# Rebalancing of ScalarE, VectorE and TensorE work across the projection, routing, shared-expert and final-accumulation phases of the fused linear-attention and MoE kernel

A Trainium2 kernel in raw Bass, reviewed for correctness before it was run.

## The reference

~~~python
import numpy as np
import jax
import jax.numpy as jnp
def _softmax(x, axis=-1):
    return jax.nn.softmax(x, axis=axis)
def _gelu(x):
    return jax.nn.gelu(x, approximate=True)
def _silu(x):
    return jax.nn.silu(x)
def _sigmoid(x):
    return jax.nn.sigmoid(x)
def _layernorm(x, axis=-1, eps=1e-05):
    m = jnp.mean(x, axis=axis, keepdims=True)
    v = jnp.var(x, axis=axis, keepdims=True)
    return (x - m) / jnp.sqrt(v + eps)
def _scatter_add(tgt, idx, src, axis=0):
    return tgt.at[idx].add(src)
def _segment_sum(src, seg, n):
    return jax.ops.segment_sum(src, seg, n)
kernel_name = 'mk_prb_d1_jaxref_r8_d4958e'
def setup_inputs(seed: int=0):
    np.random.seed(seed)
    _w = jnp.asarray
    def _L0_attn_setup():
        import jax, jax.numpy as jnp
        import numpy as np
        H = 16
        EPS_DEN = 1e-06
        def _decay_scan(x, decay, init):
            xT = jnp.moveaxis(x, 2, 0)
            def step(s, xt):
                s = decay * s + xt
                return (s, s)
            _, ys = jax.lax.scan(step, init, xT)
            return jnp.moveaxis(ys, 0, 2)
        def _phi(z):
            return jax.nn.elu(z) + 1.0
        def _reference_tuple_inner(x, w_qkv, w_out, decay_param):
            B, T, Hid = x.shape
            D = Hid // H
            qkv = x @ w_qkv
            q, k, v = jnp.split(qkv, 3, axis=-1)
            def to_bhtd(t):
                return t.reshape(B, T, H, D).transpose(0, 2, 1, 3)
            q = _phi(to_bhtd(q))
            k = _phi(to_bhtd(k))
            v = to_bhtd(v)
            decay = jax.nn.sigmoid(decay_param).reshape(1, H, 1)
            init = jnp.zeros((B, H, D), dtype=x.dtype)
            running_kv = _decay_scan(k * v, decay, init)
            running_ksum = _decay_scan(k, decay, init)
            den = jnp.clip(jnp.sum(q * running_ksum, axis=-1, keepdims=True), EPS_DEN, None)
            out = q * running_kv / den
            out = out.transpose(0, 2, 1, 3).reshape(B, T, Hid) @ w_out
            new_kv = running_kv[:, :, -1, :]
            new_ksum = running_ksum[:, :, -1, :]
            return (out, new_kv, new_ksum)
        key = jax.random.key(seed)
        k1, k2, k3 = jax.random.split(key, 3)
        x = jax.random.normal(k1, (2, 512, 256), dtype=jnp.float32)
        w_qkv = jax.random.normal(k2, (256, 768), dtype=jnp.float32) * 0.02
        w_out = jax.random.normal(k3, (256, 256), dtype=jnp.float32) * 0.02
        decay_param = jnp.full((H,), 0.95, dtype=jnp.float32)
        return {'x': x, 'w_qkv': w_qkv, 'w_out': w_out, 'decay_param': decay_param}
    _L0_attn_in = _L0_attn_setup()
    def _L0_ffn_setup():
        import jax, jax.numpy as jnp
        import numpy as np
        B, S, D, F, E, K = (2, 256, 256, 512, 8, 1)
        def _silu_mul(gu):
            g, u = jnp.split(gu, 2, axis=-1)
            return jax.nn.silu(g) * u
        def _moe_forward(hidden_states, router_w, w_gate_up, w_down, shared_gate_up, shared_down, top_k=K):
            b, s, d = hidden_states.shape
            x = hidden_states.reshape(-1, d)
            router_logits = x @ router_w.T
            topk_vals, topk_ids = jax.lax.top_k(router_logits, top_k)
            gate = jax.nn.sigmoid(topk_vals.astype(jnp.float32)).astype(x.dtype)
            xs = (x[:, None, :] * gate[:, :, None]).reshape(-1, d)
            ids_flat = topk_ids.reshape(-1)
            n_experts = w_gate_up.shape[0]
            def body(acc, inp):
                wg, wd, e = inp
                h = _silu_mul(xs @ wg)
                o = h @ wd
                mask = (ids_flat == e)[:, None]
                return (acc + jnp.where(mask, o, jnp.zeros((), o.dtype)), None)
            acc0 = jnp.zeros_like(xs)
            routed, _ = jax.lax.scan(body, acc0, (w_gate_up, w_down, jnp.arange(n_experts)))
            routed = routed.reshape(-1, top_k, d).sum(1)
            shared = _silu_mul(x @ shared_gate_up) @ shared_down
            return (routed + shared).reshape(b, s, d)
        key = jax.random.key(seed)
        ks = jax.random.split(key, 6)
        scale = 0.02
        return {'hidden_states': jax.random.normal(ks[0], (B, S, D), jnp.float32), 'router_w': jax.random.normal(ks[1], (E, D), jnp.float32) * scale, 'w_gate_up': jax.random.normal(ks[2], (E, D, 2 * F), jnp.float32) * scale, 'w_down': jax.random.normal(ks[3], (E, F, D), jnp.float32) * scale, 'shared_gate_up': jax.random.normal(ks[4], (D, 2 * F), jnp.float32) * scale, 'shared_down': jax.random.normal(ks[5], (F, D), jnp.float32) * scale}
    _L0_ffn_in = _L0_ffn_setup()
    _d = {'L0_attn_x': _L0_attn_in['x'], 'L0_attn_w_qkv': _L0_attn_in['w_qkv'], 'L0_attn_w_out': _L0_attn_in['w_out'], 'L0_attn_decay_param': _L0_attn_in['decay_param'], 'L0_ffn_router_w': _L0_ffn_in['router_w'], 'L0_ffn_w_gate_up': _L0_ffn_in['w_gate_up'], 'L0_ffn_w_down': _L0_ffn_in['w_down'], 'L0_ffn_shared_gate_up': _L0_ffn_in['shared_gate_up'], 'L0_ffn_shared_down': _L0_ffn_in['shared_down']}
    _x0 = _d['L0_attn_x']
    _d['L0_attn_x'] = jax.random.normal(jax.random.fold_in(jax.random.key(seed), 1), (1, 1024, 256), dtype=_x0.dtype)
    del _x0
    return _d
def reference(L0_attn_x, L0_attn_w_qkv, L0_attn_w_out, L0_attn_decay_param, L0_ffn_router_w, L0_ffn_w_gate_up, L0_ffn_w_down, L0_ffn_shared_gate_up, L0_ffn_shared_down):
    def _L0_attn_ref(x, w_qkv, w_out, decay_param):
        import jax, jax.numpy as jnp
        import numpy as np
        H = 16
        EPS_DEN = 1e-06
        def _decay_scan(x, decay, init):
            xT = jnp.moveaxis(x, 2, 0)
            def step(s, xt):
                s = decay * s + xt
                return (s, s)
            _, ys = jax.lax.scan(step, init, xT)
            return jnp.moveaxis(ys, 0, 2)
        def _phi(z):
            return jax.nn.elu(z) + 1.0
        def _reference_tuple_inner(x, w_qkv, w_out, decay_param):
            B, T, Hid = x.shape
            D = Hid // H
            qkv = x @ w_qkv
            q, k, v = jnp.split(qkv, 3, axis=-1)
            def to_bhtd(t):
                return t.reshape(B, T, H, D).transpose(0, 2, 1, 3)
            q = _phi(to_bhtd(q))
            k = _phi(to_bhtd(k))
            v = to_bhtd(v)
            decay = jax.nn.sigmoid(decay_param).reshape(1, H, 1)
            init = jnp.zeros((B, H, D), dtype=x.dtype)
            running_kv = _decay_scan(k * v, decay, init)
            running_ksum = _decay_scan(k, decay, init)
            den = jnp.clip(jnp.sum(q * running_ksum, axis=-1, keepdims=True), EPS_DEN, None)
            out = q * running_kv / den
            out = out.transpose(0, 2, 1, 3).reshape(B, T, Hid) @ w_out
            new_kv = running_kv[:, :, -1, :]
            new_ksum = running_ksum[:, :, -1, :]
            return (out, new_kv, new_ksum)
        return _reference_tuple_inner(x, w_qkv, w_out, decay_param)[0]
    def _L0_ffn_ref(hidden_states, router_w, w_gate_up, w_down, shared_gate_up, shared_down):
        import jax, jax.numpy as jnp
        import numpy as np
        B, S, D, F, E, K = (2, 256, 256, 512, 8, 1)
        def _silu_mul(gu):
            g, u = jnp.split(gu, 2, axis=-1)
            return jax.nn.silu(g) * u
        def _moe_forward(hidden_states, router_w, w_gate_up, w_down, shared_gate_up, shared_down, top_k=K):
            b, s, d = hidden_states.shape
            x = hidden_states.reshape(-1, d)
            router_logits = x @ router_w.T
            topk_vals, topk_ids = jax.lax.top_k(router_logits, top_k)
            gate = jax.nn.sigmoid(topk_vals.astype(jnp.float32)).astype(x.dtype)
            xs = (x[:, None, :] * gate[:, :, None]).reshape(-1, d)
            ids_flat = topk_ids.reshape(-1)
            n_experts = w_gate_up.shape[0]
            def body(acc, inp):
                wg, wd, e = inp
                h = _silu_mul(xs @ wg)
                o = h @ wd
                mask = (ids_flat == e)[:, None]
                return (acc + jnp.where(mask, o, jnp.zeros((), o.dtype)), None)
            acc0 = jnp.zeros_like(xs)
            routed, _ = jax.lax.scan(body, acc0, (w_gate_up, w_down, jnp.arange(n_experts)))
            routed = routed.reshape(-1, top_k, d).sum(1)
            shared = _silu_mul(x @ shared_gate_up) @ shared_down
            return (routed + shared).reshape(b, s, d)
        return _moe_forward(hidden_states, router_w, w_gate_up, w_down, shared_gate_up, shared_down)
    x = L0_attn_x
    xn = _layernorm(x, axis=-1)
    x = x + _L0_attn_ref(xn, L0_attn_w_qkv, L0_attn_w_out, L0_attn_decay_param) + _L0_ffn_ref(xn, L0_ffn_router_w, L0_ffn_w_gate_up, L0_ffn_w_down, L0_ffn_shared_gate_up, L0_ffn_shared_down)
    return x
_drawn_inputs = setup_inputs
def setup_inputs(seed=0):
    import zlib
    import numpy as np
    out = dict(_drawn_inputs(seed))
    spreads = {'L0_attn_decay_param': (0.949999988079071, 0.6)}
    factors = {'L0_attn_w_qkv': 23.297,
     'L0_attn_w_out': 23.071,
     'L0_ffn_router_w': 6.562,
     'L0_ffn_w_gate_up': 6.115,
     'L0_ffn_w_down': 6.098,
     'L0_ffn_shared_gate_up': 8.0,
     'L0_ffn_shared_down': 8.0}
    for name, (base, spread) in spreads.items():
        noise = np.random.default_rng([zlib.crc32(name.encode()), seed]).standard_normal(out[name].shape)
        drawn = base * np.exp(spread * noise) if base else spread * noise
        out[name] = jnp.asarray(drawn.astype(out[name].dtype))
    for name, factor in factors.items():
        out[name] = (out[name] * factor).astype(out[name].dtype)
    return out
~~~

## The kernel before

This version passed the check below.

Parts that the change does not touch are left out, as marked.

~~~python
from contextlib import ExitStack
import concourse.bass as bass
from concourse import mybir
ALU = mybir.AluOpType
ACT = mybir.ActivationFunctionType
AX = mybir.AxisListType
F32 = mybir.dt.float32
F32R = mybir.dt.float32r
BF16 = mybir.dt.bfloat16
I32 = mybir.dt.int32
P = 128
HEADS = 16
EPS_LN = 1e-5
EPS_DEN = 1e-6
SLOTS = 144
HS = SLOTS // 2
WARM = 16
def build(nc, x, w_qkv, w_out, decay_param, router_w, w_gate_up, w_down, shared_gate_up, shared_down, out):
    _, T, D = x.shape
    E, _, F2 = w_gate_up.shape
    F = F2 // 2
    NT = T // P
    KC = D // P
    FC = F // P
    NH = T // 512
    TH = NT // NH
    HC = HEADS // KC
    HD = D // HEADS
    TILES = (T + E * (SLOTS - 1)) // SLOTS
    STEPS = (T - 1) // SLOTS
    ROWS = (TILES + 2) * SLOTS
    x_rows = x.rearrange("a (i p) d -> p (a i) d", p=P)
    out_rows = out.rearrange("a (i p) d -> p (a i) d", p=P)
    sorted_rows = nc.dram_tensor("sorted_rows", (ROWS, D), F32, kind="Internal").ap()
    rden_rows = nc.dram_tensor("rden_rows", (NT * HEADS, P), F32, kind="Internal").ap()
    with ExitStack() as ctx:
        def sb(name, shape, dt):
            return ctx.enter_context(nc.sbuf_tensor(name, shape, dt))
        def sem(name):
            return ctx.enter_context(nc.semaphore(name))
# ... lines 41 to 51 left out
        ZK = 16
        ZW = ROWS * D // P // ZK
# ... lines 54 to 63 left out
        shift = sb("shift", [P, NT], F32)
        xT_hi = sb("xT_hi", [P, KC, T], F32R)
        xT_lo = sb("xT_lo", [P, KC, T], F32R)
        router = sb("router", [E, D], F32)
# ... lines 68 to 100 left out
        kv_sb = sb("kv_sb", [P, 512], F32)
        q_sb = sb("q_sb", [P, KC, T], F32)
        ksum = sb("ksum", [P, KC, T], F32)
        kvsum = sb("kvsum", [P, KC, T], F32)
        den = sb("den", [P, NT * HEADS], F32)
        rden = sb("rden", [P, NT * HEADS], F32)
# ... lines 107 to 111 left out
        sgu_lo = sb("sgu_lo", [P, KC, F2], F32R)
        sdn = sb("sdn", [P, FC, D], F32)
        hT_hi = [sb(f"hT_hi{n}", [P, FC, 512], F32R) for n in range(NH)]
        hT_lo = [sb(f"hT_lo{n}", [P, FC, 512], F32R) for n in range(NH)]
        gu = [sb(f"gu{p}", [P, KC, F2], F32) for p in range(2)]
        dn = [sb(f"dn{p}", [P, FC, D], F32) for p in range(2)]
        yT = sb("yT", [P, KC, SLOTS], F32)
        yrow = sb("yrow", [HS, 2, D], F32)
        early = wqkv[:, :, :].rearrange("p c n -> p (c n)")
        xg = early[0:HS, 0:2 * D].rearrange("p (j d) -> p j d", j=2)
        xgT = k_sb[:, 0:KC * SLOTS].rearrange("p (c s) -> p c s", c=KC)
        hr = early[:, 2 * D:2 * D + FC * SLOTS].rearrange("p (f s) -> p f s", f=FC)
        second_hi = wqkv_hi[:, :, :].rearrange("p c n -> p (c n)")
        second_lo = wqkv_lo[:, :, :].rearrange("p c n -> p (c n)")
        sdn_hi = second_hi[:, 0:FC * D].rearrange("p (f d) -> p f d", f=FC)
        sdn_lo = second_lo[:, 0:FC * D].rearrange("p (f d) -> p f d", f=FC)
        wout_hi = second_hi[:, FC * D:(FC + KC) * D].rearrange("p (c d) -> p c d", c=KC)
        wout_lo = second_lo[:, FC * D:(FC + KC) * D].rearrange("p (c d) -> p c d", c=KC)
        h_sb = sgu[:, 0, :].rearrange("p (b t) -> p b t", b=2)
        act_sb = rz
        silu_sb = [early[:, 2 * D:].rearrange("p (b t) -> p b t", b=2), rz]
        rspread = ksum
        y_tok = q_sb[:, :, :].rearrange("p c (j d) -> p (c j) d", d=D)
        ps = ctx.enter_context(nc.psum_tensor("ps", [P, 8, 512], F32))
        ROUTE = 6
        logit_ps = ps[:, ROUTE, 0:NT * 2 * E].rearrange("p (i h e) -> p h e i", h=2, e=E)
        rank_ps = ps[:, ROUTE, 128:128 + NT * E]
        count_ps = ps[:, ROUTE, 192:192 + NT * E]
        s_x = [sem(f"s_x{n}") for n in range(2 * NH)]
        s_router = sem("s_router")
        s_dec = sem("s_dec")
# ... lines 143 to 154 left out
        s_xna = sem("s_xna")
        s_xT = sem("s_xT")
        s_rT = sem("s_rT")
        s_rhi = sem("s_rhi")
        s_rlo = sem("s_rlo")
        s_xhi = sem("s_xhi")
        s_xlo = sem("s_xlo")
        s_logit = sem("s_logit")
# ... lines 163 to 166 left out
        s_slot = sem("s_slot")
        s_plan = sem("s_plan")
        s_xs = sem("s_xs")
        s_scatter = sem("s_scatter")
# ... lines 171 to 180 left out
        s_qmin = sem("s_qmin")
        s_qk = sem("s_qk")
        s_den = sem("s_den")
        s_rden = sem("s_rden")
        s_rdT = sem("s_rdT")
# ... lines 186 to 212 left out
        s_gather = sem("s_gather")
        s_acc = sem("s_acc")
        s_sum = sem("s_sum")
        s_fin = sem("s_fin")
        s_out = sem("s_out")
        s_dve = sem("s_dve")
        block = ctx.enter_context(nc.Block())
        gu_dram = w_gate_up.rearrange("e (c p) n -> e p c n", p=P)
        dn_dram = w_down.rearrange("e (c p) n -> e p c n", p=P)
        gate_bank = [(4, 0)[f % 2] for f in range(FC)] + [(2, 0)[f % 2] for f in range(FC)]
        def three(o, w_hi, w_lo, m_hi, m_lo, start, stop):
            nc.tensor.matmul(o, w_hi, m_hi, start=start, stop=False)
            nc.tensor.matmul(o, w_hi, m_lo, start=False, stop=False)
            return nc.tensor.matmul(o, w_lo, m_hi, start=False, stop=stop)
        @block.sync
        def _(sp):
            for n in range(2 * NH):
                two = slice(2 * n, 2 * n + 2)
                sp.dma_start(x_sb[:, two, :], x_rows[:, two, :]).then_inc(s_x[n], 16)
            sp.dma_start(router[:, :], router_w).then_inc(s_router, 16)
            sp.dma_start(dec_in[:, :], decay_param.rearrange("(h o) -> h o", o=1)).then_inc(s_dec, 16)
# ... lines 234 to 258 left out
            for i in range(NT):
                sp.wait_ge(s_fin, i + 1)
                sp.dma_start(out_rows[:, i, :], x_sb[:, i, :]).then_inc(s_out, 16)
            sp.wait_ge(s_out, 16 * NT)
        @block.gpsimd
        def _(pool):
            def pool_q(a):
# ... lines 266 to 268 left out
                pool.wait_ge(s_qmin, a)
                pool.tensor_tensor(q_sb[:, c, n * 512:(n + 1) * 512], ez[:, 1, :], rz[:, 1, :], ALU.add).then_inc(s_q, 1)
            pool.memset(zeros[:, :], 0.0).then_inc(s_const, 1)
            pool.memset(ident[:, :], 0.0).then_inc(s_const, 1)
# ... lines 273 to 300 left out
            for k, j in enumerate((1, 2, 0)):
                if k == 0:
                    pool.wait_ge(s_whk, 1)
                else:
                    pool.wait_ge(s_whi, k)
                cols = slice(j * D, (j + 1) * D)
                pool.tensor_tensor(wqkv_lo[:, :, cols], wqkv[:, :, cols], wqkv_hi[:, :, cols].bitcast(F32), ALU.subtract).then_inc(s_wlo, 1)
            for k in range(4):
                pool.wait_ge(s_shi, k + 1)
                c, cols = k // 2, slice((k % 2) * F, (k % 2 + 1) * F)
                pool.tensor_tensor(sgu_lo[:, c, cols], sgu[:, c, cols], sgu_hi[:, c, cols].bitcast(F32), ALU.subtract).then_inc(s_slo, 1)
            pool.wait_ge(s_zero, 16)
            pool.wait_ge(s_yrow, 1)
# ... lines 314 to 324 left out
            pool.dma_start(xg, sorted_rows[SLOTS:2 * SLOTS, :].rearrange("(j p) d -> p j d", p=HS)).then_inc(s_xg, 16)
            pool.wait_ge(s_plan, 1)
            total = pool.value_load(plan[0:1, E - 1:E], min_val=E, max_val=TILES)
            with pool.Fori(0, total) as t:
# ... lines 329 to 337 left out
            for i in range(NT):
                pool.indirect_dma_start(y_tok[:, i, :], None, sorted_rows,
                                        bass.IndirectOffsetOnAxis(ap=slot_row[:, i:i + 1], axis=0)).then_inc(s_gather, 16)
            pool.wait_ge(s_gather, 16 * NT)
            pool.wait_ge(s_xg, 16 * total + 16)
        @block.scalar
        def _(act):
            A = nc.scalar.activation
            def norm(n):
                act.wait_ge(s_rstd, n + 1)
                for i in (n * TH + 2, n * TH + 3):
                    A(xn[:, i, :], x_sb[:, i, :], ACT.Identity, scale=rstd[:, i:i + 1], bias=shift[:, i:i + 1]).then_inc(s_xna, 1)
            act.wait_ge(s_ve, 1)
            A(sd[:, 0:TH], ve[:, 0:TH], ACT.Sqrt).then_inc(s_sd, 1)
            norm(0)
            act.wait_ge(s_rT, 1)
            A(rT[:, :, 0, :], ps[:, 7, 0:KC * E].rearrange("p (c e) -> p c e", e=E), ACT.Copy).then_inc(s_rhi, 1)
            act.wait_ge(s_xT, TH)
            for c in range(KC):
                A(xT_hi[:, c, 0:512], ps[:, 4 + c, :], ACT.Copy).then_inc(s_xhi, 1)
            act.wait_ge(s_wqkv, 16)
            for j in (2, 0):
                A(wqkv_hi[:, :, j * D:(j + 1) * D], wqkv[:, :, j * D:(j + 1) * D], ACT.Copy).then_inc(s_whi, 1)
            act.wait_ge(s_ve, 2)
            A(sd[:, TH:NT], ve[:, TH:NT], ACT.Sqrt).then_inc(s_sd, 1)
            norm(1)
            act.wait_ge(s_dec, 16)
            A(dec_e[:, :], dec_in[:, :], ACT.Exp, scale=-1.0).then_inc(s_dece, 1)
            def scale_tokens(tiles):
                act.wait_ge(s_xT, NT)
                act.wait_ge(s_slot, 1)
                for i in tiles:
                    A(xn[:, i, :], xn[:, i, :], ACT.Identity, scale=gate[:, i:i + 1]).then_inc(s_xs, 1)
            for a in range(2 * NH):
                if a == 2:
                    act.wait_ge(s_top, 1)
                    A(gexp[:, :], top[:, :], ACT.Exp, scale=-1.0).then_inc(s_gexp, 1)
                if a == 3:
                    scale_tokens(range(3))
                for j, t in ((0, 3 * a), (1, 3 * a + 2)):
                    act.wait_ge(s_qkv, t + 1)
                    if a >= 1:
                        act.wait_ge((s_kv, s_q)[j], a)
                    A(ez[:, j, :], ps[:, t % 4, :], ACT.Exp)
                    A(rz[:, j, :], ps[:, t % 4, :], ACT.Relu).then_inc(s_er, 1)
                    if t == 3 * 3:
                        scale_tokens(range(3, NT))
                if a == 0:
                    act.wait_ge(s_sgu, 16)
                    for c in range(KC):
                        for h in range(2):
                            A(sgu_hi[:, c, h * F:(h + 1) * F], sgu[:, c, h * F:(h + 1) * F], ACT.Copy).then_inc(s_shi, 1)
            def sorted_copy(done):
                act.wait_ge(s_xgT, done)
                A(xgT, ps[:, 4, 0:KC * SLOTS].rearrange("p (c s) -> p c s", c=KC), ACT.Copy).then_inc(s_xgc, 1)
            def shared_silu(n):
                for f in range(FC + 1):
                    k = n * FC + f
                    if f < FC:
                        act.wait_ge(s_sg, 2 * k + 1)
                        if k >= 2:
                            act.wait_ge(s_sh, k - 1)
                        A(silu_sb[n][:, k % 2, :], ps[:, gate_bank[k], :], ACT.Silu).then_inc(s_ss, 1)
                    if n == 0 and f == FC:
                        act.wait_ge(s_rdT, 1)
                        A(rdT[:, :], ps[:, 7, 0:P], ACT.Copy).then_inc(s_rdTc, 1)
                        sorted_copy(1)
                    if f >= 1:
                        act.wait_ge(s_sh, k)
                        A(hT_hi[n][:, f - 1, :], h_sb[:, (k - 1) % 2, :], ACT.Copy).then_inc(s_shh, 1)
            act.wait_ge(s_wlo, 3)
            shared_silu(0)
            act.wait_ge(s_sdn, 16)
            A(sdn_hi, sdn[:, :, :], ACT.Copy).then_inc(s_phi, 1)
            act.wait_ge(s_wout, 16)
            A(wout_hi, wout[:, :, :], ACT.Copy).then_inc(s_phi, 1)
            act.wait_ge(s_q, 2 * NH)
            act.wait_ge(s_plan, 1)
            total = act.value_load(plan[0:1, E - 1:E], min_val=E, max_val=TILES)
            with act.Fori(0, total) as t:
                for h in range(2):
                    act.wait_ge(s_gup, 2 * t + (h + 1))
                    A(act_sb[:, h, 0:2 * SLOTS], ps[:, 2 * h, 0:2 * SLOTS], ACT.Silu).then_inc(s_silu, 1)
                sorted_copy(t + 2)
                act.wait_ge(s_down, t + 1)
                A(yT[:, :, :], ps[:, 5:7, 0:SLOTS], ACT.Copy).then_inc(s_yT, 1)
            for c in range(KC):
                act.wait_ge(s_att, c + 1)
                A(att_hi[:, c, :], kvsum[:, c, :], ACT.Copy).then_inc(s_atth, 1)
            shared_silu(1)
        @block.vector
        def _(dve):
# ... lines 430 to 434 left out
            V = nc.vector
            def statistics(i):
                if i % 2 == 0:
                    dve.wait_ge(s_x[i // 2], 16)
                return V.bn_stats(bn[:, i, :], x_sb[:, i, :])
            def variances(n):
                for i in range(n * TH, (n + 1) * TH):
                    ins = V.bn_aggr(mv[:, i, :], bn[:, i, :])
                link(ins)
                h = slice(n * TH, (n + 1) * TH)
                V.tensor_scalar(ve[:, h], mv[:, h, 1], EPS_LN, None, ALU.add).then_inc(s_ve, 1)
            def normalise(n):
                h = slice(n * TH, (n + 1) * TH)
                dve.wait_ge(s_sd, n + 1)
                link(V.reciprocal(rs[:, h], sd[:, h]))
                link(V.tensor_tensor(rt[:, h], rs[:, h], rs[:, h], ALU.mult))
                link(V.tensor_tensor(rt[:, h], rt[:, h], ve[:, h], ALU.mult))
                link(V.tensor_scalar(rt[:, h], rt[:, h], -0.5, 1.5, ALU.mult, ALU.add))
                link(V.tensor_tensor(rstd[:, h], rs[:, h], rt[:, h], ALU.mult))
                V.scalar_tensor_tensor(shift[:, h], mv[:, h, 0], -1.0, rstd[:, h], ALU.mult, ALU.mult).then_inc(s_rstd, 1)
                for i in (n * TH, n * TH + 1):
                    V.tensor_scalar(xn[:, i, :], x_sb[:, i, :], mv[:, i, 0:1], rstd[:, i:i + 1], ALU.subtract, ALU.mult).then_inc(s_xn, 1)
            def x_lo(n):
                cols = slice(n * 512, (n + 1) * 512)
                if n:
                    dve.wait_ge(s_xT, NT)
                    for c in range(KC):
                        V.tensor_copy(xT_hi[:, c, cols], ps[:, 4 + c, :]).then_inc(s_xhi, 1)
                for c in range(KC):
                    dve.wait_ge(s_xhi, 2 * n + c + 1)
                    V.tensor_tensor(xT_lo[:, c, cols], ps[:, 4 + c, :], xT_hi[:, c, cols].bitcast(F32), ALU.subtract).then_inc(s_xlo, 1)
            em_b = em[:, :].unsqueeze(2).broadcast_to([P, E, NT])
            flat = "p e i -> p (e i)"
            def choose():
                dve.wait_ge(s_logit, 1)
                link(V.tensor_copy(low_logits[:, :, :], logit_ps[:, 1, :, :]))
                link(V.tensor_tensor(logits[:, :, :], low_logits[:, :, :], logit_ps[:, 0, :, :], ALU.add))
                V.tensor_reduce(top[:, :], logits[:, :, :].rearrange("p e i -> p i e"), AX.X, ALU.max).then_inc(s_top, 1)
                dve.wait_ge(s_top, 1)
                link(V.tensor_tensor(is_top[:, :, :], logits[:, :, :], top[:, :].unsqueeze(1).broadcast_to([P, E, NT]), ALU.is_equal))
                dve.wait_ge(s_const, 18)
                link(V.tensor_tensor(cand[:, :, :], is_top[:, :, :], em_b, ALU.mult))
                link(V.tensor_reduce(first[:, :], cand[:, :, :].rearrange("p e i -> p i e"), AX.X, ALU.min))
                V.tensor_tensor(chosen[:, :, :], em_b, first[:, :].unsqueeze(1).broadcast_to([P, E, NT]), ALU.is_equal).then_inc(s_chosen, 1)
            def place():
                dve.wait_ge(s_rank, 1)
                link(V.tensor_tensor_scan(upto[:, :, :].rearrange(flat), restart[:, :, :].rearrange(flat), count_ps, 0.0, ALU.mult, ALU.add))
                link(V.tensor_tensor(pos[:, :, :].rearrange(flat), upto[:, :, :].rearrange(flat), count_ps, ALU.subtract))
                link(V.tensor_tensor(pos[:, :, :].rearrange(flat), pos[:, :, :].rearrange(flat), rank_ps, ALU.add))
                link(V.tensor_tensor(over[:, :, :], upto[:, :, NT - 1:NT].broadcast_to([P, E, STEPS]), steps[:, :, :], ALU.is_gt))
                link(V.tensor_reduce(tiles_of[:, :], over[:, :, :], AX.X, ALU.add))
                link(V.tensor_scalar(tiles_one[:, :], tiles_of[:, :], 1.0, None, ALU.add))
                link(V.tensor_tensor_scan(tiles_upto[:, :], ones8[:, :], tiles_one[:, :], 0.0, ALU.mult, ALU.add))
                link(V.tensor_tensor(base[:, :], tiles_upto[:, :], tiles_one[:, :], ALU.subtract))
                link(V.scalar_tensor_tensor(pos[:, :, :], base[:, :].unsqueeze(2).broadcast_to([P, E, NT]), float(SLOTS), pos[:, :, :], ALU.mult, ALU.add))
                link(V.tensor_tensor(pos[:, :, :], pos[:, :, :], chosen[:, :, :], ALU.mult))
                link(V.tensor_reduce(slot[:, :], pos[:, :, :].rearrange("p e i -> p i e"), AX.X, ALU.add))
                dve.wait_ge(s_gexp, 1)
                link(V.tensor_scalar(gone[:, :], gexp[:, :], 1.0, None, ALU.add))
                V.reciprocal(gate[:, :], gone[:, :])
                V.tensor_scalar(slot_row[:, :], slot[:, :], float(SLOTS), None, ALU.add).then_inc(s_slot, 1)
                V.tensor_copy(plan[:, :], tiles_upto[0:1, :]).then_inc(s_plan, 1)
            for i in range(TH):
                ins = statistics(i)
            link(ins)
# ... lines 500 to 504 left out
            V.tensor_tensor(rT[:, :, 1, :], ps[:, 7, 0:KC * E].rearrange("p (c e) -> p c e", e=E),
                            rT[:, :, 0, :].bitcast(F32), ALU.subtract).then_inc(s_rlo, 1)
            statistics(TH)
            statistics(TH + 1)
            x_lo(0)
            statistics(TH + 2)
            link(statistics(TH + 3))
            variances(1)
            normalise(1)
            dve.wait_ge(s_dece, 1)
            link(V.tensor_scalar(dec_1[:, :], dec_e[:, :], 1.0, None, ALU.add))
            V.reciprocal(dec_h[:, :], dec_1[:, :]).then_inc(s_dech, 1)
            x_lo(1)
            for a in range(2 * NH):
                if a == 2:
                    choose()
                n, c = a // 2, a % 2
                cols = slice(n * 512, (n + 1) * 512)
                rate = decay[:, c:c + 1].broadcast_to([P, 512])
                dve.wait_ge(s_er, 2 * a + 1)
                link(V.scalar_tensor_tensor(k_sb[:, :], ez[:, 0, :], 1.0, rz[:, 0, :], ALU.min, ALU.add))
                dve.wait_ge(s_qkv, 3 * a + 2)
                V.tensor_tensor(kv_sb[:, :], k_sb[:, :], ps[:, (3 * a + 1) % 4, :], ALU.mult).then_inc(s_kv, 1)
                if a == 0:
                    dve.wait_ge(s_decp, 1)
                    link(V.tensor_copy(decay[:, :], ps[:, 7, 64:64 + KC]))
                if a == 2:
                    place()
                V.tensor_tensor_scan(ksum[:, c, cols], rate, k_sb[:, :], ksum[:, c, n * 512 - 1:n * 512] if n else 0.0, ALU.mult, ALU.add)
                dve.wait_ge(s_kv, a + 1)
                link(V.tensor_tensor_scan(kvsum[:, c, cols], rate, kv_sb[:, :], kvsum[:, c, n * 512 - 1:n * 512] if n else 0.0, ALU.mult, ALU.add))
                if a in (0, 2 * NH - 1):
                    dve.wait_ge(s_er, 2 * a + 2)
                    V.scalar_tensor_tensor(q_sb[:, c, cols], ez[:, 1, :], 1.0, rz[:, 1, :], ALU.min, ALU.add).then_inc(s_q, 1)
            def shared_hidden(n, f):
                k = n * FC + f
                if f < FC:
                    dve.wait_ge(s_ss, k + 1)
                    dve.wait_ge(s_sg, 2 * k + 2)
                    if k >= 2:
                        dve.wait_ge(s_shl, k - 1)
                    V.tensor_tensor(h_sb[:, k % 2, :], silu_sb[n][:, k % 2, :], ps[:, gate_bank[k] + 1, :], ALU.mult).then_inc(s_sh, 1)
                if f >= 1:
                    dve.wait_ge(s_shh, k)
                    V.tensor_tensor(hT_lo[n][:, f - 1, :], h_sb[:, (k - 1) % 2, :], hT_hi[n][:, f - 1, :].bitcast(F32), ALU.subtract).then_inc(s_shl, 1)
            dve.wait_ge(s_slo, 4)
            dve.wait_ge(s_q, 2 * NH)
            shared_hidden(0, 0)
            for c in range(KC):
                V.tensor_tensor(ksum[:, c, :], q_sb[:, c, :], ksum[:, c, :], ALU.mult).then_inc(s_qk, 1)
            for f in range(1, FC):
                shared_hidden(0, f)
                if f <= KC:
                    link(V.tensor_tensor(kvsum[:, f - 1, :], q_sb[:, f - 1, :], kvsum[:, f - 1, :], ALU.mult))
            dve.wait_ge(s_den, 1)
            link(V.tensor_scalar(den[:, :], ps[:, ROUTE, 0:NT * HEADS], EPS_DEN, None, ALU.max))
            V.reciprocal(rden[:, :], den[:, :]).then_inc(s_rden, 1)
            shared_hidden(0, FC)
            dve.wait_ge(s_phi, 2)
            V.tensor_tensor(sdn_lo, sdn[:, :, :], sdn_hi.bitcast(F32), ALU.subtract).then_inc(s_plo, 1)
            V.tensor_tensor(wout_lo, wout[:, :, :], wout_hi.bitcast(F32), ALU.subtract).then_inc(s_plo, 1)
            def rows_copy(t):
                dve.wait_ge(s_yback, t + 1)
                dve.wait_ge(s_ystore, 16 * t + 16)
                V.tensor_copy(yrow[:, :, :].rearrange("p j d -> p (j d)"), ps[0:HS, 7, :]).then_inc(s_yrow, 1)
            dve.wait_ge(s_plan, 1)
            total = dve.value_load(plan[0:1, E - 1:E], min_val=E, max_val=TILES)
            with dve.Fori(0, total) as t:
                for h in range(2):
                    dve.wait_ge(s_silu, 2 * t + (h + 1))
                    V.tensor_tensor(hr[:, 2 * h:2 * h + 2, :].rearrange("p f s -> p (f s)"), act_sb[:, h, 0:2 * SLOTS],
                                    ps[:, 2 * h + 1, 0:2 * SLOTS], ALU.mult).then_inc(s_hr, 1)
                    if h == 0:
                        rows_copy(t)
            rows_copy(total)
            dve.wait_ge(s_spread, 16 * HEADS)
            for c in range(KC):
                V.tensor_tensor(kvsum[:, c, :], kvsum[:, c, :], rspread[:, c, :], ALU.mult).then_inc(s_att, 1)
            for f in range(FC + 1):
                shared_hidden(1, f)
                if f < KC:
                    dve.wait_ge(s_atth, f + 1)
                    V.tensor_tensor(att_lo[:, f, :], kvsum[:, f, :], att_hi[:, f, :].bitcast(F32), ALU.subtract).then_inc(s_attl, 1)
            dve.wait_ge(s_gather, 16 * NT)
            for i in range(NT):
                V.tensor_tensor(x_sb[:, i, :], x_sb[:, i, :], y_tok[:, i, :], ALU.add).then_inc(s_sum, 1)
            for i in range(NT):
                dve.wait_ge(s_acc, i + 1)
                dve.wait_ge(s_sum, i + 1)
                V.tensor_tensor(x_sb[:, i, :], x_sb[:, i, :], ps[:, 4 + i % TH, 0:D], ALU.add).then_inc(s_fin, 1)
        @block.tensor
        def _(pe):
            mm = nc.tensor.matmul
            tr = nc.tensor.transpose
            def transpose_tokens(n):
                for j in range(TH):
                    i = n * TH + j
                    if j < 2:
                        pe.wait_ge(s_xn, 2 * n + j + 1)
                    else:
                        pe.wait_ge(s_xna, 2 * n + j - 1)
                    if n and j == 0:
                        pe.wait_ge(s_xlo, 2)
                    for c in range(KC):
                        ins = tr(ps[:, 4 + c, j * P:(j + 1) * P], xn[:, i, c * P:(c + 1) * P], ident[:, :])
                    ins.then_inc(s_xT, 1)
            def router_logits(n):
                pe.wait_ge(s_rlo, 1)
                pe.wait_ge(s_xlo, 2 * n + 2)
                for i in range(n * TH, (n + 1) * TH):
                    cols = slice(i * P, (i + 1) * P)
                    both = ps[:, ROUTE, i * 2 * E:(i + 1) * 2 * E]
                    mm(both, xT_hi[:, 0, cols], rT[:, 0, :, :].rearrange("p h e -> p (h e)"), start=True, stop=False)
                    for c in range(KC):
                        mm(both[:, 0:E], xT_lo[:, c, cols], rT[:, c, 0, :], start=False, stop=False, skip_group_check=True)
                    ins = mm(both, xT_hi[:, 1, cols], rT[:, 1, :, :].rearrange("p h e -> p (h e)"), start=False, stop=True)
                if n:
                    ins.then_inc(s_logit, 1)
            def ranks():
# ... lines 624 to 626 left out
                mm(count_ps, ones[:, :], pick, start=True, stop=True).then_inc(s_rank, 1)
            def qkv_tile(t):
                a, j = t // 3, (1, 2, 0)[t % 3]
                n, c = a // 2, a % 2
                if t == 0:
                    pe.wait_ge(s_whk, 1)
                else:
                    if t < 3:
                        pe.wait_ge(s_whi, t)
                    pe.wait_ge(s_xlo, 2 * n + 2)
                if t >= 4:
                    u = t - 4
                    if u % 3 == 1:
                        pe.wait_ge(s_kv, u // 3 + 1)
                    else:
                        pe.wait_ge(s_er, 2 * (u // 3) + (1 if u % 3 == 0 else 2))
                rows = slice(n * 512, (n + 1) * 512)
                cols = slice(j * D + c * P, j * D + (c + 1) * P)
                o = ps[:, t % 4, :]
                for kc in range(KC):
                    if t == 0:
                        pe.wait_ge(s_xhi, kc + 1)
                    mm(o, wqkv_hi[:, kc, cols], xT_hi[:, kc, rows], start=(kc == 0), stop=False)
                for kc in range(KC):
                    if t == 0:
                        pe.wait_ge(s_xlo, kc + 1)
                    mm(o, wqkv_hi[:, kc, cols], xT_lo[:, kc, rows], start=False, stop=False)
                if t < 3:
                    pe.wait_ge(s_wlo, t + 1)
                for kc in range(KC):
                    ins = mm(o, wqkv_lo[:, kc, cols], xT_hi[:, kc, rows], start=False, stop=(kc == KC - 1))
                ins.then_inc(s_qkv, 1)
            def shared_tile(n, f, u):
                k = n * FC + f
                if k == 0:
                    pe.wait_ge(s_slo, 3 + u)
                if k == 1 and u == 0:
                    pe.wait_ge(s_er, 4 * NH - 1)
                if k >= 2:
                    pe.wait_ge((s_ss, s_sh)[u], k - 1)
                for kc in range(KC):
                    col = u * F + f * P
                    ins = three(ps[:, gate_bank[k] + u, :], sgu_hi[:, kc, col:col + P], sgu_lo[:, kc, col:col + P],
                                xT_hi[:, kc, n * 512:(n + 1) * 512], xT_lo[:, kc, n * 512:(n + 1) * 512], kc == 0, kc == KC - 1)
                ins.then_inc(s_sg, 1)
            def denominators(tiles):
                pe.wait_ge(s_qk, KC)
                for i in tiles:
                    for c in range(KC):
                        col = i * HEADS + c * HC
                        ins = mm(ps[:, ROUTE, col:col + HC], ksum[:, c, i * P:(i + 1) * P], head_of[:, :], start=True, stop=True)
                return ins
            def transpose_sorted(loaded):
                pe.wait_ge(s_xg, loaded)
                for c in range(KC):
                    for j in range(2):
                        col = c * SLOTS + j * HS
                        ins = tr(ps[:, 4, col:col + HS], xg[:, j, c * P:(c + 1) * P], ident[0:HS, 0:HS])
                ins.then_inc(s_xgT, 1)
# ... lines 686 to 699 left out
            transpose_tokens(0)
            for t in range(4):
                qkv_tile(t)
            transpose_tokens(1)
            pe.wait_ge(s_dech, 1)
            for c in range(KC):
                ins = mm(ps[:, 7, 64 + c:65 + c], spread[:, c, :], dec_h[:, :], start=True, stop=True)
            ins.then_inc(s_decp, 1)
            router_logits(0)
            for t in range(4, 6):
                qkv_tile(t)
            router_logits(1)
            qkv_tile(6)
            qkv_tile(7)
            ranks()
            for t in range(8, 11):
                qkv_tile(t)
            ends = []
            def read_end():
                e = len(ends)
                ends.append(pe.value_load(plan[0:1, e:e + 1], min_val=e + 1, max_val=TILES))
            for u in range(2):
                shared_tile(0, 0, u)
            qkv_tile(11)
            pe.wait_ge(s_plan, 1)
            for f in range(1, FC):
                for u in range(2):
                    shared_tile(0, f, u)
                    read_end()
                    if f >= 2:
                        k = 2 * (f - 2) + u
                        ins = denominators((2 * k, 2 * k + 1))
            ins.then_inc(s_den, 1)
            while len(ends) < E:
                read_end()
            pe.wait_ge(s_rden, 1)
            tr(ps[:, 7, 0:P], rden[:, :], ident[:, :]).then_inc(s_rdT, 1)
            pe.wait_ge(s_ss, FC - 1)
            transpose_sorted(16)
            pe.wait_ge(s_sh, FC)
            pe.wait_ge(s_rdTc, 1)
            pe.wait_ge(s_er, 4 * NH)
            pe.wait_ge(s_kv, 2 * NH)
            for e in range(E):
                p = e % 2
                pe.wait_ge(s_gu[p], 16 * (e // 2) + 16)
                with pe.Fori(ends[e - 1] if e else 0, ends[e]) as t:
                    pe.wait_ge(s_xgc, t + 1)
                    for h in range(2):
# ... lines 749 to 757 left out
                            transpose_back(t + 1)
                    transpose_sorted(16 * t + 32)
                    pe.wait_ge(s_dn[p], 16 * (e // 2) + 16)
                    for h in range(2):
                        pe.wait_ge(s_hr, 2 * t + (h + 1))
                        for c in range(KC):
                            for f in (2 * h, 2 * h + 1):
                                ins = mm(ps[:, 5 + c, 0:SLOTS], dn[p][:, f, c * P:(c + 1) * P], hr[:, f, :],
                                         start=(f == 0), stop=(f == FC - 1))
                    ins.then_inc(s_down, 1)
            total = ends[E - 1]
            pe.wait_ge(s_yrow, total + 1)
            transpose_back(total + 1)
            for f in range(FC):
                for u in range(2):
                    shared_tile(1, f, u)
            def finish(n):
                for i in range(n * TH, (n + 1) * TH):
                    j = i % TH
                    if n:
                        pe.wait_ge(s_fin, i - TH + 1)
                    rows = slice(j * P, (j + 1) * P)
                    o = ps[:, 4 + j, 0:D]
                    for f in range(FC):
                        three(o, hT_hi[n][:, f, rows], hT_lo[n][:, f, rows], sdn_hi[:, f, :], sdn_lo[:, f, :], f == 0, False)
                    rows = slice(i * P, (i + 1) * P)
                    for c in range(KC):
                        ins = three(o, att_hi[:, c, rows], att_lo[:, c, rows], wout_hi[:, c, :], wout_lo[:, c, :], False, c == KC - 1)
                    ins.then_inc(s_acc, 1)
            pe.wait_ge(s_shl, FC)
            pe.wait_ge(s_plo, 2)
            pe.wait_ge(s_attl, KC)
            pe.wait_ge(s_xgc, total + 1)
            pe.wait_ge(s_yrow, total + 2)
            finish(0)
            pe.wait_ge(s_shl, 2 * FC)
            finish(1)
_INS = ['L0_attn_x', 'L0_attn_w_qkv', 'L0_attn_w_out', 'L0_attn_decay_param', 'L0_ffn_router_w', 'L0_ffn_w_gate_up',
        'L0_ffn_w_down', 'L0_ffn_shared_gate_up', 'L0_ffn_shared_down']
_OUTS = [((1, 1024, 256), 'float32')]
def kernel(**inputs):
# ... lines 799 to 804 left out
    for name in _INS:
        a = _np.ascontiguousarray(inputs[name])
        arrays[f"in_{name}_dram"] = a
        args.append(nc.dram_tensor(f"in_{name}_dram", a.shape, _mybir.dt.from_np(a.dtype), kind="ExternalInput").ap())
    for i, (shape, dtype) in enumerate(_OUTS):
        dt = _mybir.dt.from_np(_np.dtype(dtype))
        args.append(nc.dram_tensor(f"out_{i}_dram", shape, dt, kind="ExternalOutput").ap())
    build(nc, *args)
    r = _run(nc, [arrays], core_ids=[0])
    return r.results[0]["out_0_dram"]
~~~

## The change

The change shortens stalls by moving work between engines and reordering each engine's stream. ScalarE takes the second-half rounding of `xT_hi`, routing's `choose()` moves one trip earlier, and most token scaling moves behind the last projection tile. TensorE finishes all projection tiles before the shared expert, and the denominators start once the first half of `ksum` is multiplied by q. At the end, the first four output tiles add the PSUM result before the gathered expert rows, so `finish(1)` no longer waits for the gather.

~~~diff
--- before.py
+++ after.py
@@ -346,16 +346,18 @@
             def norm(n):
                 act.wait_ge(s_rstd, n + 1)
                 for i in (n * TH + 2, n * TH + 3):
                     A(xn[:, i, :], x_sb[:, i, :], ACT.Identity, scale=rstd[:, i:i + 1], bias=shift[:, i:i + 1]).then_inc(s_xna, 1)
+            def x_hi(n):
+                act.wait_ge(s_xT, TH * (n + 1))
+                for c in range(KC):
+                    A(xT_hi[:, c, n * 512:(n + 1) * 512], ps[:, 4 + c, :], ACT.Copy).then_inc(s_xhi, 1)
             act.wait_ge(s_ve, 1)
             A(sd[:, 0:TH], ve[:, 0:TH], ACT.Sqrt).then_inc(s_sd, 1)
             norm(0)
             act.wait_ge(s_rT, 1)
             A(rT[:, :, 0, :], ps[:, 7, 0:KC * E].rearrange("p (c e) -> p c e", e=E), ACT.Copy).then_inc(s_rhi, 1)
-            act.wait_ge(s_xT, TH)
-            for c in range(KC):
-                A(xT_hi[:, c, 0:512], ps[:, 4 + c, :], ACT.Copy).then_inc(s_xhi, 1)
+            x_hi(0)
             act.wait_ge(s_wqkv, 16)
             for j in (2, 0):
                 A(wqkv_hi[:, :, j * D:(j + 1) * D], wqkv[:, :, j * D:(j + 1) * D], ACT.Copy).then_inc(s_whi, 1)
             act.wait_ge(s_ve, 2)
@@ -371,18 +373,18 @@
             for a in range(2 * NH):
                 if a == 2:
                     act.wait_ge(s_top, 1)
                     A(gexp[:, :], top[:, :], ACT.Exp, scale=-1.0).then_inc(s_gexp, 1)
-                if a == 3:
-                    scale_tokens(range(3))
                 for j, t in ((0, 3 * a), (1, 3 * a + 2)):
                     act.wait_ge(s_qkv, t + 1)
                     if a >= 1:
                         act.wait_ge((s_kv, s_q)[j], a)
                     A(ez[:, j, :], ps[:, t % 4, :], ACT.Exp)
                     A(rz[:, j, :], ps[:, t % 4, :], ACT.Relu).then_inc(s_er, 1)
+                    if t == 0:
+                        x_hi(1)
                     if t == 3 * 3:
-                        scale_tokens(range(3, NT))
+                        scale_tokens(range(3))
                 if a == 0:
                     act.wait_ge(s_sgu, 16)
                     for c in range(KC):
                         for h in range(2):
@@ -404,8 +406,9 @@
                         sorted_copy(1)
                     if f >= 1:
                         act.wait_ge(s_sh, k)
                         A(hT_hi[n][:, f - 1, :], h_sb[:, (k - 1) % 2, :], ACT.Copy).then_inc(s_shh, 1)
+            scale_tokens(range(3, NT))
             act.wait_ge(s_wlo, 3)
             shared_silu(0)
             act.wait_ge(s_sdn, 16)
             A(sdn_hi, sdn[:, :, :], ACT.Copy).then_inc(s_phi, 1)
@@ -455,12 +458,8 @@
                 for i in (n * TH, n * TH + 1):
                     V.tensor_scalar(xn[:, i, :], x_sb[:, i, :], mv[:, i, 0:1], rstd[:, i:i + 1], ALU.subtract, ALU.mult).then_inc(s_xn, 1)
             def x_lo(n):
                 cols = slice(n * 512, (n + 1) * 512)
-                if n:
-                    dve.wait_ge(s_xT, NT)
-                    for c in range(KC):
-                        V.tensor_copy(xT_hi[:, c, cols], ps[:, 4 + c, :]).then_inc(s_xhi, 1)
                 for c in range(KC):
                     dve.wait_ge(s_xhi, 2 * n + c + 1)
                     V.tensor_tensor(xT_lo[:, c, cols], ps[:, 4 + c, :], xT_hi[:, c, cols].bitcast(F32), ALU.subtract).then_inc(s_xlo, 1)
             em_b = em[:, :].unsqueeze(2).broadcast_to([P, E, NT])
@@ -513,30 +512,33 @@
             normalise(1)
             dve.wait_ge(s_dece, 1)
             link(V.tensor_scalar(dec_1[:, :], dec_e[:, :], 1.0, None, ALU.add))
             V.reciprocal(dec_h[:, :], dec_1[:, :]).then_inc(s_dech, 1)
-            x_lo(1)
             for a in range(2 * NH):
-                if a == 2:
-                    choose()
                 n, c = a // 2, a % 2
                 cols = slice(n * 512, (n + 1) * 512)
                 rate = decay[:, c:c + 1].broadcast_to([P, 512])
                 dve.wait_ge(s_er, 2 * a + 1)
                 link(V.scalar_tensor_tensor(k_sb[:, :], ez[:, 0, :], 1.0, rz[:, 0, :], ALU.min, ALU.add))
                 dve.wait_ge(s_qkv, 3 * a + 2)
                 V.tensor_tensor(kv_sb[:, :], k_sb[:, :], ps[:, (3 * a + 1) % 4, :], ALU.mult).then_inc(s_kv, 1)
                 if a == 0:
+                    x_lo(1)
                     dve.wait_ge(s_decp, 1)
                     link(V.tensor_copy(decay[:, :], ps[:, 7, 64:64 + KC]))
+                if a == 1:
+                    choose()
                 if a == 2:
                     place()
                 V.tensor_tensor_scan(ksum[:, c, cols], rate, k_sb[:, :], ksum[:, c, n * 512 - 1:n * 512] if n else 0.0, ALU.mult, ALU.add)
                 dve.wait_ge(s_kv, a + 1)
                 link(V.tensor_tensor_scan(kvsum[:, c, cols], rate, kv_sb[:, :], kvsum[:, c, n * 512 - 1:n * 512] if n else 0.0, ALU.mult, ALU.add))
                 if a in (0, 2 * NH - 1):
                     dve.wait_ge(s_er, 2 * a + 2)
                     V.scalar_tensor_tensor(q_sb[:, c, cols], ez[:, 1, :], 1.0, rz[:, 1, :], ALU.min, ALU.add).then_inc(s_q, 1)
+            def times_q(sums, c, n):
+                cols = slice(n * 512, (n + 1) * 512)
+                return V.tensor_tensor(sums[:, c, cols], q_sb[:, c, cols], sums[:, c, cols], ALU.mult)
             def shared_hidden(n, f):
                 k = n * FC + f
                 if f < FC:
                     dve.wait_ge(s_ss, k + 1)
@@ -548,15 +550,19 @@
                     dve.wait_ge(s_shh, k)
                     V.tensor_tensor(hT_lo[n][:, f - 1, :], h_sb[:, (k - 1) % 2, :], hT_hi[n][:, f - 1, :].bitcast(F32), ALU.subtract).then_inc(s_shl, 1)
             dve.wait_ge(s_slo, 4)
             dve.wait_ge(s_q, 2 * NH)
+            for c in range(KC):
+                times_q(ksum, c, 0).then_inc(s_qk, 1)
             shared_hidden(0, 0)
             for c in range(KC):
-                V.tensor_tensor(ksum[:, c, :], q_sb[:, c, :], ksum[:, c, :], ALU.mult).then_inc(s_qk, 1)
+                times_q(ksum, c, 1).then_inc(s_qk, 1)
             for f in range(1, FC):
                 shared_hidden(0, f)
                 if f <= KC:
-                    link(V.tensor_tensor(kvsum[:, f - 1, :], q_sb[:, f - 1, :], kvsum[:, f - 1, :], ALU.mult))
+                    for n in range(NH):
+                        ins = times_q(kvsum, f - 1, n)
+                    link(ins)
             dve.wait_ge(s_den, 1)
             link(V.tensor_scalar(den[:, :], ps[:, ROUTE, 0:NT * HEADS], EPS_DEN, None, ALU.max))
             V.reciprocal(rden[:, :], den[:, :]).then_inc(s_rden, 1)
             shared_hidden(0, FC)
@@ -584,12 +590,17 @@
                 shared_hidden(1, f)
                 if f < KC:
                     dve.wait_ge(s_atth, f + 1)
                     V.tensor_tensor(att_lo[:, f, :], kvsum[:, f, :], att_hi[:, f, :].bitcast(F32), ALU.subtract).then_inc(s_attl, 1)
+            for i in range(TH):
+                dve.wait_ge(s_acc, i + 1)
+                V.tensor_tensor(x_sb[:, i, :], x_sb[:, i, :], ps[:, 4 + i, 0:D], ALU.add).then_inc(s_sum, 1)
             dve.wait_ge(s_gather, 16 * NT)
             for i in range(NT):
-                V.tensor_tensor(x_sb[:, i, :], x_sb[:, i, :], y_tok[:, i, :], ALU.add).then_inc(s_sum, 1)
-            for i in range(NT):
+                if i < TH:
+                    dve.wait_ge(s_sum, i + 1)
+                V.tensor_tensor(x_sb[:, i, :], x_sb[:, i, :], y_tok[:, i, :], ALU.add).then_inc(s_fin if i < TH else s_sum, 1)
+            for i in range(TH, NT):
                 dve.wait_ge(s_acc, i + 1)
                 dve.wait_ge(s_sum, i + 1)
                 V.tensor_tensor(x_sb[:, i, :], x_sb[:, i, :], ps[:, 4 + i % TH, 0:D], ALU.add).then_inc(s_fin, 1)
         @block.tensor
@@ -669,9 +680,9 @@
                     ins = three(ps[:, gate_bank[k] + u, :], sgu_hi[:, kc, col:col + P], sgu_lo[:, kc, col:col + P],
                                 xT_hi[:, kc, n * 512:(n + 1) * 512], xT_lo[:, kc, n * 512:(n + 1) * 512], kc == 0, kc == KC - 1)
                 ins.then_inc(s_sg, 1)
             def denominators(tiles):
-                pe.wait_ge(s_qk, KC)
+                pe.wait_ge(s_qk, KC * (max(tiles) // TH + 1))
                 for i in tiles:
                     for c in range(KC):
                         col = i * HEADS + c * HC
                         ins = mm(ps[:, ROUTE, col:col + HC], ksum[:, c, i * P:(i + 1) * P], head_of[:, :], start=True, stop=True)
@@ -708,31 +719,27 @@
             router_logits(0)
             for t in range(4, 6):
                 qkv_tile(t)
             router_logits(1)
-            qkv_tile(6)
-            qkv_tile(7)
+            for t in range(6, 9):
+                qkv_tile(t)
             ranks()
-            for t in range(8, 11):
+            for t in range(9, 12):
                 qkv_tile(t)
             ends = []
             def read_end():
                 e = len(ends)
                 ends.append(pe.value_load(plan[0:1, e:e + 1], min_val=e + 1, max_val=TILES))
-            for u in range(2):
-                shared_tile(0, 0, u)
-            qkv_tile(11)
-            pe.wait_ge(s_plan, 1)
-            for f in range(1, FC):
+            for f in range(FC):
                 for u in range(2):
                     shared_tile(0, f, u)
+                    if f == 0 and u == 0:
+                        pe.wait_ge(s_plan, 1)
                     read_end()
-                    if f >= 2:
-                        k = 2 * (f - 2) + u
-                        ins = denominators((2 * k, 2 * k + 1))
-            ins.then_inc(s_den, 1)
-            while len(ends) < E:
-                read_end()
+                    if (f, u) == (2, 1):
+                        denominators(range(3))
+                    if (f, u) == (3, 0):
+                        denominators(range(3, NT)).then_inc(s_den, 1)
             pe.wait_ge(s_rden, 1)
             tr(ps[:, 7, 0:P], rden[:, :], ident[:, :]).then_inc(s_rdT, 1)
             pe.wait_ge(s_ss, FC - 1)
             transpose_sorted(16)
@@ -766,17 +773,19 @@
                                          start=(f == 0), stop=(f == FC - 1))
                     ins.then_inc(s_down, 1)
             total = ends[E - 1]
             pe.wait_ge(s_yrow, total + 1)
+            shared_tile(1, 0, 0)
             transpose_back(total + 1)
-            for f in range(FC):
+            shared_tile(1, 0, 1)
+            for f in range(1, FC):
                 for u in range(2):
                     shared_tile(1, f, u)
             def finish(n):
                 for i in range(n * TH, (n + 1) * TH):
                     j = i % TH
                     if n:
-                        pe.wait_ge(s_fin, i - TH + 1)
+                        pe.wait_ge(s_sum, i - TH + 1)
                     rows = slice(j * P, (j + 1) * P)
                     o = ps[:, 4 + j, 0:D]
                     for f in range(FC):
                         three(o, hT_hi[n][:, f, rows], hT_lo[n][:, f, rows], sdn_hi[:, f, :], sdn_lo[:, f, :], f == 0, False)
~~~

## The check

The check is the build for the chip, then a run in the instruction-level simulator with its race detector on. The run must end, and the outputs must be finite and agree with the reference within bounds. The ways it can end:

A. it passes
B. a data race: two accesses to the same memory (SBUF, PSUM or DRAM) that nothing orders, a PSUM bank conflict among them
C. a semaphore race: a wait that different increments can meet, or an increment or clear that is not ordered with a wait and can change what the wait sees
D. deadlock or hang: instructions wait on each other for ever, whether the build finds the cycle, the simulator stops, or the run times out
E. NaN or inf turns up in an output or on the way
F. wrong values: finite, but they differ from the reference by more than the check allows
G. a read of memory that was never written or still holds another tile's data, or an access out of bounds
H. the build refuses the kernel: no space, an operand or instruction that the hardware rules do not allow, or a check of the builder such as low-precision accumulation
I. the chip stops the program with an error

## The review, before the run

**`xT_hi`/`xT_lo`, second half (banks 4, 5).** `x_hi(1)` now runs on ScalarE after the `t == 0` pair and waits `s_xT >= 8`. That needs `transpose_tokens(1)`, which follows qkv tiles 0..3. None of those tiles waits on `s_er` (`if t >= 4`), and `norm(1)` and `normalise(1)` come earlier, so there is no cycle. VectorE's `x_lo(1)` waits `s_xhi >= 3, 4`. While it reads bank 4, ScalarE reads bank 5. `s_xhi` now has a single incrementing engine. The next write to banks 4/5 is `shared_tile(0, 0, u)`, after tiles 6+ have waited `s_xlo >= 4`.

**Routing order.** `choose()` at a=1 needs `s_logit`. That follows tiles 4 and 5, which need `s_er >= 1` and `s_kv >= 1`, and `s_xlo >= 4`, which a=0 supplies. ScalarE's `s_top` wait at a=2 is therefore met without later work. Tile 8 now precedes `ranks()` and needs `s_kv >= 2`, which is incremented before `choose()`. `place()` at a=2 waits for `s_rank` and `s_gexp`; both are reachable. In bank 6, logits are read before `s_chosen` and ranks are written after it.

**Tile 11 before the shared tiles.** It waits `s_kv >= 3`, incremented before `place()`. Shared k=1 overwrites banks 0/1 under `s_er >= 7`, which covers tiles 8 and 9, both read only by ScalarE.

**`ends`.** Four f by two u gives exactly eight reads, so dropping the `while` loses nothing. `s_plan` is waited before the first read.

**Denominators.** `s_qk` goes 2 (first half, both c), then 4. `range(3)` waits 2 and reads columns below 384. `range(3, NT)` waits 2*(7//4+1) = 4. VectorE reaches 4 after `shared_hidden(0, 0)`, which needs only `s_sg >= 2` and `s_ss >= 1`, so PE blocking at (3,0) is harmless. `s_den` sits on the last matmul. `times_q` follows `s_q >= 4` and the linked last scan.

**After the expert loop.** `shared_tile(1, 0, 0)` writes bank 2 before `transpose_back`. The last trip's `s_hr >= 2t + 2` proves that ScalarE's read of bank 2 and VectorE's read of bank 3 are over. Bank 7 is still protected by `pe.wait_ge(s_yrow, total + 1)`. The tile's own wait, `s_ss >= 3`, was met long before.

**Final accumulation.** `s_sum` 1..4 now means that the PSUM read of banks 4..7 is done, which is what `pe.wait_ge(s_sum, i - TH + 1)` needs. The y additions then raise `s_fin` 1..4 and `s_sum` 5..8. The last loop waits `s_sum` 5..8 and raises `s_fin` 5..8. SP's `s_fin >= i + 1` thus always sees row i complete. All of these increments come from VectorE in program order. The same-engine read of `x_sb` is covered by `dve.wait_ge(s_sum, i + 1)`. PE's `s_shl >= 8` before `finish(1)` is raised before VectorE waits on `s_acc`.

**Numerics.** ScalarE Copy to float32r already produced the first half. Only the addition order changes for four output tiles. No shapes or allocations change.

**Least trust: `scale_tokens` against GpSimd.** Only three tokens are now scaled before ScalarE's `t = 11` wait, `s_q >= 3`, which needs `pool_q(2)`. The `pool_q` calls are in lines not shown. If `pool_q(2)` stood behind a scatter of token 3 or later, the old order would run and the new one would deadlock: Pool would wait for `s_xs >= 4`, and ScalarE would wait for `s_q`. `pool_q(2)` needs only `s_er >= 6`, available before any scaling in either version, so its natural place is ahead of the scatters. `pool_q(1)` must already be there, because the old a=2 wait needed it.

The remaining five scalings come before `shared_silu(0)`, so the first sorted load and `sorted_copy(1)` are still fed.

A 0.87, B 0.04, C 0.02, D 0.04, E 0.003, F 0.015, G 0.005, H 0.005, I 0.002

Forecast: A

## The result

The version passed the check.

## Which parts matter

Each of these was run through the same check:

- the change without its part at lines 588 to 715 (from `dve.wait_ge(s_gather, 16 * NT)`) of the kernel before: deadlocked ("DeadlockException: Deadlock detected! / simulate(): machine quiescent with 18 timeline(s) still parked — deadlock: /   core 0 I-1055: parked on DeviceAcquire { device: Engine { engine: PE, component: WAIT_STAGE }, role: OTHER, parts: DeviceParts { mask: 65535, mode: 0 } }")
- the change without its part at lines 721 to 778 (from `for u in range(2):`) of the kernel before: failed with a data race ("PsumBankConflict: PSUM bank conflict (core 0): Activation READ(ps) and the earlier PE WRITE(ps) both use PSUM bank 3, partitions 0-31, and nothing orders them: the earlier instruction is PE instruction #157 and engine Activation is only synchronized with PE instructions through #142. Two engines may not access one 2048-byte PSUM bank within the same 32-partition quadrant at the same time, reads included and whether or not their bytes overlap (here partitions 0-127 on PE and 0-127 on Activation): the bank is one single-ported RAM per partition and the har")

## Why

The version passed. The two runs with a part left out both turn on how many times projection tile 11 is issued. The other places below rest on the code and on the pass alone.

**Tile 11 is issued exactly once.** The new PE stream issues tiles 0 to 3, 4 and 5, `for t in range(6, 9)` and `for t in range(9, 12)`, which gives `s_qkv` twelve increments. The old stream stopped its loop at 10 and issued `qkv_tile(11)` after `shared_tile(0, 0, u)`. The change touches both places, and the split of the parts falls between them.

Without the first part, the old `for t in range(8, 11)` stands with the new shared loop, so no tile 11 exists and `s_qkv` stops at 11.
- In ScalarE's stream, `act.wait_ge(s_qkv, t + 1)` at t = 11 asks for 12 and stands before `shared_silu(0)`.
- In PE's stream, the wait of the k = 2 gate tile, `s_ss >= 1`, stands after every projection tile.
- PE therefore waits for ScalarE, and ScalarE waits for an increment that no instruction makes.

The tool shows an instruction parked on PE's wait stage. That PE is held at the k = 2 wait is a count from the code.

Without the second part, tile 11 is issued twice. Its only reuse guard is `pe.wait_ge(s_kv, u // 3 + 1)`, that is `s_kv >= 3`. That guard covers VectorE's read of tile 7 and not ScalarE's read of the first tile 11. ScalarE reads bank 3 only for tiles 3 and 11, and tile 7 waits `s_er >= 3` before overwriting tile 3. The reported conflict on bank 3 is therefore the second tile 11 against ScalarE's read of the first.

**Shared tiles after tile 11.** Shared k = 1 reuses banks 0 and 1 under `pe.wait_ge(s_er, 4 * NH - 1)`. Seven increments cover ScalarE's reads of tiles 8 and 9, the last tenants.

**Second half of `xT_hi`.** `x_hi(1)` waits `s_xT >= 8`. PE reaches that after tiles 0 to 3, none of which needs `s_er`. VectorE subtracts only after `s_xhi` 3 and then 4, so ScalarE may be on bank 5 while VectorE is on bank 4, but they never share a bank.

**Denominators.** `s_qk` reaches 2 for the first halves and 4 for the second. `KC * (max(tiles) // TH + 1)` gives 2 for `range(3)` and 4 for `range(3, NT)`. Had the wait stayed at `KC`, PE could have read second-half columns of `ksum` before the product with q (not tested: the first omission keeps that wait but stops before PE reaches it).

**Final accumulation.** `s_sum` 1 to 4 now follows VectorE's reads of banks 4 to 7, and `pe.wait_ge(s_sum, i - TH + 1)` asks for just those. The additions of y raise `s_fin` to 4 and `s_sum` to 8. The last loop raises `s_fin` to 8, so each stored row holds both terms. Changing PE's wait to `s_sum` under the old VectorE order would have let it overwrite banks still unread, because `s_sum` then meant only that y was added. The first omission does combine these two, but its missing tile 11 stops it long before, so this slip was not tested.

**Earlier routing.** `choose()` in trip a = 1 needs `s_logit`. PE gets there with `s_er >= 1`, `s_kv >= 1` and `s_xlo >= 4`, all supplied in trip a = 0.

**Not settled.** Pool's scatter and `pool_q` order is in lines left out, so only the pass shows that three early scalings are compatible with it. No run isolates `x_hi`, `choose`, the denominator wait or the final accumulation.

## On a chip

The pass leaves open how closely a chip's activation results match the simulator's. Whether the reordering saves any time is shown by nothing above.

## The review in hindsight

The forecast of A was right. The deciding step was counting each moved semaphore against its new meaning: `s_sum` 1..4 "now means that the PSUM read of banks 4..7 is done", `s_qk` reaching 2 and then 4, and shared k=1 under `s_er >= 7`, which "covers tiles 8 and 9". Each is closed by a line of code and agrees with the pass.

One gap is real though harmless here. Under "Tile 11 before the shared tiles" the review checks the `s_kv >= 3` wait and the reuse of banks 0 and 1. It does not say that the tile is issued exactly once, so that `s_qkv` reaches 12. Both runs with a part left out failed on that count, one with no tile 11 and one with two. Listing the ranges 0–3, 4–5, 6–8 and 9–11 and noting that `qkv_tile(11)` was removed from its old place would have closed it.

The place given the least trust, `scale_tokens` against Pool, was a sensible choice, since it rests on lines left out. The pass closes it; no run tests it separately.

## What to carry to other kernels

When a numbered step moves between loops, list every place that issues it and check that it appears exactly once and that the semaphore's total reaches the largest wait. In the runs above, leaving tile 11 out gave a deadlock and issuing it twice gave a PSUM bank conflict. The reuse guard here was written for the bank's previous tenant, so it did not protect against a second copy of the same step.
